# A change to a kernel

A Trainium2 kernel in raw Bass. Each change is traced through the code before it is run; then its result is given, and at the end why.

## The kernel

This version passes the check below. Parts that the changes do not touch are left out, as marked.

~~~python
from contextlib import ExitStack
import math
import numpy as np
import concourse.bass as bass
from concourse import mybir
P = 128
NB = 8
L = 512
D = 256
NT = L // P
KD = D // P
EPS = 1e-5
# ... lines 13 to 17 left out
I32 = mybir.dt.int32
U32 = mybir.dt.uint32
BF16 = mybir.dt.bfloat16
STAGES = (0, 1, 2, 3, 4, 5, 6, 7)
class Scope:
# ... lines 23 to 29 left out
    def sb(self, name, shape, dt=F32):
        return self.ctx.enter_context(self.nc.sbuf_tensor(f"{self.stage}_{name}", shape, dt))
    def ps(self, name, shape, dt=F32):
        return self.ctx.enter_context(self.nc.psum_tensor(f"{self.stage}_{name}", shape, dt))
    def sem(self, name):
        s = self.ctx.enter_context(self.nc.semaphore(f"{self.stage}_{name}"))
        self.sems.append(s)
        return s
    def clear(self):
        for s in self.sems:
            self.nc.sync.sem_clear(s)
        self.nc.all_engine_barrier(sem_only=True)
class Chain:
    def __init__(self, eng, sem):
        self.eng, self.sem, self.n = eng, sem, 0
    def link(self, ins):
        self.n += 1
        ins.then_inc(self.sem, 1)
        self.eng.wait_ge(self.sem, self.n)
# ... lines 49 to 52 left out
        self.xn = sc.sb("xn", [P, NT, D])
        self.xnT = sc.sb("xnT", [P, KD, L])
        self.stat = sc.sb("stat", [P, NT, 6])
        self.mv = sc.sb("mv", [P, NT, 2])
        self.rstd = sc.sb("rstd", [P, NT])
        self.ystat = sc.sb("ystat", [P, NT, 6])
        self.ymv = sc.sb("ymv", [P, NT, 2])
        self.yrstd = sc.sb("yrstd", [P, NT])
        self.ynm = sc.sb("ynm", [P, NT])
        self.yn = sc.sb("yn", [P, NT, D])
        self.x_in = sc.sem("x_in")
        self.xr_in = sc.sem("xr_in")
        self.var_ready = sc.sem("var_ready")
        self.rstd_ready = sc.sem("rstd_ready")
        self.xn_ready = sc.sem("xn_ready")
        self.xnT_ready = sc.sem("xnT_ready")
        self.y_var_ready = sc.sem("y_var_ready")
        self.y_scale_ready = sc.sem("y_scale_ready")
        self.yn_ready = sc.sem("yn_ready")
# ... lines 72 to 76 left out
def norm_in_vector(nc, dve, n, link):
    dve.wait_ge(n.x_in, 16)
    for t in range(NT):
        last = nc.vector.bn_stats(n.stat[:, t, :], n.x[:, t, :])
    link(last)
    for t in range(NT):
        last = nc.vector.bn_aggr(n.mv[:, t, :], n.stat[:, t, :])
# ... lines 84 to 88 left out
def norm_in_pool(nc, pool, n, eps):
    pool.wait_ge(n.var_ready, 1)
    nc.gpsimd.tensor_scalar(n.rstd[:, :], n.mv[:, :, 1], EPS, None, ALU.add).then_inc(n.rstd_ready, 1)
    pool.wait_ge(n.rstd_ready, 1)
    nc.gpsimd.tensor_tensor(n.rstd[:, :], n.rstd[:, :], eps.minus_half[:, 0:NT], ALU.pow).then_inc(n.rstd_ready, 1)
def norm_in_tensor(nc, pe, n, xT_ps, ident):
    for t in range(NT):
        pe.wait_ge(n.xn_ready, t + 1)
        for k in range(KD):
            last = nc.tensor.transpose(xT_ps[k][:, t * P:(t + 1) * P], n.xn[:, t, k * P:(k + 1) * P], ident[:, :])
    last.then_inc(n.xT_ps_ready, 1)
def norm_in_evacuate(nc, act, n, xT_ps):
    act.wait_ge(n.xT_ps_ready, 1)
    for k in range(KD):
        nc.scalar.activation(n.xnT[:, k, :], xT_ps[k][:, :], ACT.Copy).then_inc(n.xnT_ready, 1)
def norm_out_vector(nc, dve, n, link, y):
    for t in range(NT):
        last = nc.vector.bn_stats(n.ystat[:, t, :], y(t))
    link(last)
    for t in range(NT):
        last = nc.vector.bn_aggr(n.ymv[:, t, :], n.ystat[:, t, :])
    last.then_inc(n.y_var_ready, 1)
def norm_out_scalar(nc, act, n, y):
    act.wait_ge(n.y_scale_ready, 3)
    for t in range(NT):
        nc.scalar.activation(n.yn[:, t, :], y(t), ACT.Identity, bias=n.ynm[:, t:t + 1],
                             scale=n.yrstd[:, t:t + 1]).then_inc(n.yn_ready, 1)
def norm_out_pool(nc, pool, n, eps):
    pool.wait_ge(n.y_var_ready, 1)
    nc.gpsimd.tensor_scalar(n.yrstd[:, :], n.ymv[:, :, 1], EPS, None, ALU.add)
    nc.gpsimd.tensor_scalar(n.ynm[:, :], n.ymv[:, :, 0], -1.0, None, ALU.mult).then_inc(n.y_scale_ready, 1)
# ... lines 120 to 123 left out
    nc.gpsimd.tensor_tensor(n.ynm[:, :], n.ynm[:, :], n.yrstd[:, :], ALU.mult).then_inc(n.y_scale_ready, 1)
    pool.wait_ge(n.xr_in, 16)
    for t in range(NT):
        pool.wait_ge(n.yn_ready, t + 1)
        nc.gpsimd.tensor_tensor(n.yn[:, t, :], n.yn[:, t, :], n.xr[:, t, :], ALU.add).then_inc(n.x_out, 1)
def norm_out_store(sp, n, dst, b):
    sp.wait_ge(n.x_out, NT)
    sp.dma_start(rows(dst)[b], n.yn[:, :, :]).then_inc(n.x_stored, 16)
    sp.wait_ge(n.x_stored, 16)
def load_rows(sp, n, src, b):
    sp.dma_start(n.xr[:, :, :], rows(src)[(b + NB - 1) & (NB - 1)]).then_inc(n.xr_in, 16)
    sp.dma_start(n.x[:, :, :], rows(src)[(b + 1) & (NB - 1)]).then_inc(n.x_in, 16)
def last_norm(nc, sc, n, src, dst, c, y, dch):
    with nc.Block() as block:
        @block.sync
        def _(sp):
            sp.dma_start(n.xr[:, :, :], rows(src)[NB - 1]).then_inc(n.xr_in, 16)
            norm_out_store(sp, n, dst, NB - 1)
        @block.vector
        def _(dve):
            norm_out_vector(nc, dve, n, Chain(dve, dch).link, y)
        @block.scalar
        def _(act):
            norm_out_scalar(nc, act, n, y)
        @block.gpsimd
        def _(pool):
            norm_out_pool(nc, pool, n, c)
    sc.clear()
def first_norm(nc, sc, n, src, c, xT_ps, dch, y):
    with nc.Block() as block:
        @block.sync
        def _(sp):
            sp.dma_start(n.x[:, :, :], rows(src)[0]).then_inc(n.x_in, 16)
        @block.vector
        def _(dve):
            link = Chain(dve, dch).link
            for t in range(NT):
                last = nc.vector.memset(y(t), 0.0)
            link(last)
            norm_in_vector(nc, dve, n, link)
        @block.gpsimd
        def _(pool):
            norm_in_pool(nc, pool, n, c)
        @block.tensor
        def _(pe):
            norm_in_tensor(nc, pe, n, xT_ps, c.ident)
        @block.scalar
        def _(act):
            norm_in_evacuate(nc, act, n, xT_ps)
    sc.clear()
class Consts:
    pass
def constants(nc, ctx):
    c = Consts()
    c.ident = ctx.enter_context(nc.sbuf_tensor("ident", [P, P], F32))
    c.minus_half = ctx.enter_context(nc.sbuf_tensor("minus_half", [P, 64], F32))
# ... lines 180 to 186 left out
    with nc.Block() as block:
        @block.gpsimd
        def _(pool):
            nc.gpsimd.memset(c.ident[:, :], 0.0)
# ... lines 191 to 195 left out
            nc.gpsimd.memset(c.minus_half[:, :], -0.5).then_inc(const_done, 1)
            pool.wait_ge(const_done, 1)
            for ident in (c.ident, c.ident16):
                nc.gpsimd.affine_select(out=ident[:, :], in_=ident[:, :], compare_op=ALU.not_equal, fill=1.0,
# ... lines 200 to 203 left out
                                    base=0, pattern=[[1, P]], channel_multiplier=-1).then_inc(const_done, 1)
            pool.wait_ge(const_done, 5)
    return c
def norm_in_vector_stats(nc, dve, n, link):
    dve.wait_ge(n.x_in, 16)
    for t in range(NT):
        last = nc.vector.bn_stats(n.stat[:, t, :], n.x[:, t, :])
    link(last)
    for t in range(NT):
        last = nc.vector.bn_aggr(n.mv[:, t, :], n.stat[:, t, :])
    last.then_inc(n.var_ready, 1)
def norm_in_vector_scale(nc, dve, n):
    dve.wait_ge(n.rstd_ready, 2)
    for t in range(NT):
        nc.vector.tensor_scalar(n.xn[:, t, :], n.x[:, t, :], n.mv[:, t, 0:1], n.rstd[:, t:t + 1],
                                ALU.subtract, ALU.mult).then_inc(n.xn_ready, 1)
def scores_in(nc, act, b, z, lg, pL, first, second):
    act.wait_ge(z["lg_ps"], b + 1)
    part, at = (first, b) if b < NB // 2 else (second, b - NB // 2)
    nc.scalar.activation(lg[part, at * L:(at + 1) * L], pL[b % 2][part, :], ACT.Copy).then_inc(z["lg_ready"], 1)
def add_rows(nc, pool, b, ring, z, out, res):
    pool.wait_ge(z["sum_ready"], b + 1)
# ... lines 226 to 391 stand in the diff
    JH = H // P
    NE = E + 1
    T = NB * L
    TT = T // P
    TILES = T * TOP // P + E - 1
    W_ROW = D + 1
    RING = 4
    XRING = 8
    DEEP = 4
    BLANK = (TILES + 2) // 3
    slots_d = nc.dram_tensor("top2_slots", [TILES * P, W_ROW], F32, kind="Internal").ap()
    done_d = nc.dram_tensor("top2_done", [TOP * T + TILES * P, D], F32, kind="Internal").ap()
    with Scope(nc, "top2") as sc:
        w1 = sc.sb("w1", [P, NE * KD, H])
        w3 = sc.sb("w3", [P, NE * KD, H])
        w2 = sc.sb("w2", [P, NE * JH, D])
        wr = sc.sb("wr", [P, KD, E])
        xall = sc.sb("xall", [P, TT, W_ROW])
        xT_sh = sc.sb("xT_sh", [P, NB, KD * L])
        x_in = sc.sb("x_in", [P, 2, NT, D])
        flat_in = x_in[:, :, :, :].rearrange("p a t d -> p a (t d)")
        g, hT = (flat_in[:, i, :].rearrange("p (a l) -> p a l", a=2) for i in range(2))
        stat = sc.sb("stat", [P, 2, NT, 6])
        mv = sc.sb("mv", [P, 2, NT, 2])
        rstd = sc.sb("rstd", [P, 2, NT])
# ... lines 417 to 437 left out
        of_tile_i = sc.sb("of_tile_i", [P, TILES], I32)
        slot = [sc.sb(f"slot{i}", [P, TT], U32) for i in range(TOP)]
        token = sc.sb("token", [P, TT], U32)
        bank = [sc.ps(f"bank{k}", [P, L]) for k in range(8)]
        sems = ("w_in", "var_ready", "rstd_ready", "xn_ready", "xT_ps", "xT_ready", "r_ps", "max_ready",
                "exp_ready", "picked_ready", "rank_ps", "slot_ready", "id_ready", "tile_ready", "spare_in", "sent",
                "gu_ps", "g_ready", "h_ready", "y_ps", "sh_ready", "xg_ps", "xgT_ready", "t_gu_ps",
                "t_g_ready", "t_h_ready", "hT_ps", "hT_ready", "t_y_ps", "t_y_ready",
                "sum_ready", "y_var", "y_scale", "yn_ready", "x_out", "dch", "pch", "consts", "blank")
# ... lines 447 to 453 left out
        rows_of = lambda a: a.rearrange("(b p t) d -> b p t d", t=NT, p=P)
        rows_in = lambda a: a.rearrange("b (p t) d -> b p t d", t=NT)
        blanks = [(i * BLANK, min((i + 1) * BLANK, TILES), t.rearrange("p a d -> p (a d)")[:, 0:BLANK * W_ROW]
                   .rearrange("p (i d) -> p i d", d=W_ROW)) for i, t in enumerate((w1, w3, w2))]
# ... lines 458 to 472 left out
        with nc.Block() as block:
            @block.sync
            def _(sp):
                sp.dma_start(wr[:, :, :], w["L3_ffn_w_router"].rearrange("(k p) e -> p k e", p=P)).then_inc(wr_in, 16)
                for b in range(NB):
                    if b >= 2:
                        sp.wait_ge(z["xn_ready"], b - 1)
                    sp.dma_start(x_in[:, b % 2, :, :], rows_in(src)[b]).then_inc(x_ready[b % 2], 16)
# ... lines 481 to 515 left out
            def _(dve):
                link = Chain(dve, z["dch"]).link
                def stats(b):
# ... lines 519 to 525 left out
                def scale(b):
                    dve.wait_ge(z["rstd_ready"], 2 * (b + 1))
                    for t in range(NT):
                        last = nc.vector.tensor_scalar(xall[:, b * NT + t, 0:D], x_in[:, b % 2, t, :], mv[:, b % 2, t, 0:1],
                                                       rstd[:, b % 2, t:t + 1], ALU.subtract, ALU.mult)
                    last.then_inc(z["xn_ready"], 1)
# ... lines 532 to 598 left out
                def product(j):
                    dve.wait_ge(z["t_g_ready"], j + 1)
                    if j >= 2:
                        dve.wait_ge(z["hT_ps"], j - 1)
                    nc.vector.tensor_tensor(g[:, j % 2, :], g[:, j % 2, :], bank[2 + j % 2][:, :], ALU.mult)\
                        .then_inc(z["t_h_ready"], 1)
                def turned(j):
                    dve.wait_ge(z["hT_ps"], j + 1)
                    if j >= 2:
                        dve.wait_ge(z["t_y_ps"], j - 1)
                    nc.vector.tensor_copy(hT[:, j % 2, :], bank[4][:, :]).then_inc(z["hT_ready"], 1)
# ... lines 610 to 638 left out
            def _(act):
# ... lines 640 to 665 left out
                def out(j):
                    act.wait_ge(z["t_y_ps"], j + 1)
                    if j >= RING:
                        act.wait_ge(y_sent[j % RING], 16 * (j // RING))
                    nc.scalar.activation(y[:, j % RING, :], bank[6 + j % 2][:, 0:D], ACT.Copy).then_inc(z["t_y_ready"], 1)
# ... lines 671 to 683 left out
                for b in range(NB):
                    act.wait_ge(z["y_scale"], 3 * (b + 1))
                    for t in range(NT):
                        last = nc.scalar.activation(shared(b)[:, t, :], shared(b)[:, t, :], ACT.Identity,
                                                    bias=nm[:, b % 2, t:t + 1], scale=rstd[:, b % 2, t:t + 1])
                    last.then_inc(z["yn_ready"], 1)
            @block.tensor
            def _(pe):
# ... lines 692 to 764 left out
                def up(j):
# ... lines 766 to 775 left out
                def down(j):
# ... lines 777 to 796 left out
            def _(pool):
                def add_rows(b):
                    pool.wait_ge(z["yn_ready"], b + 1)
                    nc.gpsimd.tensor_tensor(xres[:, b, :, :], xres[:, b, :, :], shared(b), ALU.add).then_inc(z["x_out"], 1)
# ... lines 801 to 868 left out
def stage_mqa(nc, w, src, dst, c):
    DH = w["L1_attn_Wkv"].shape[1] // 2
    H = w["L1_attn_Wq"].shape[1] // DH
    SCALE = float(np.float32(1.0 / np.sqrt(DH)))
    units = [(h, q) for h in range(H) for q in range(NT)]
    with Scope(nc, "mqa") as sc:
# ... lines 875 to 894 left out
        pY = sc.ps("pY", [P, NT, D])
        w_in = sc.sem("w_in")
# ... lines 897 to 912 left out
        with nc.Fori(0, NB) as b:
            with nc.Block() as block:
                @block.sync
                def _(sp):
                    load_rows(sp, n, src, b)
                    norm_out_store(sp, n, dst, (b + NB - 1) & (NB - 1))
                @block.vector
                def _(dve):
                    link = Chain(dve, dch).link
                    norm_out_vector(nc, dve, n, link, lambda t: pY[:, t, :])
                    for i in range(H + 1):
                        dve.wait_ge(proj_ps, i + 1)
                        out, bias = (kT[:, :], bk[:, 0:1]) if i == 0 else (qT[:, i - 1, :], bq[:, i - 1:i])
# ... lines 926 to 941 left out
                    def evacuate(u):
# ... lines 943 to 958 left out
                def _(act):
# ... lines 960 to 963 left out
                    for u, (h, q) in enumerate(units):
# ... lines 965 to 967 left out
                        nc.scalar.activation(prob[:, u % 3, 0:(q + 1) * P], pS[u % 2][:, 0:(q + 1) * P], ACT.Exp,
                                             bias=nmax[:, u:u + 1], accum_out=rsum[:, u:u + 1]).then_inc(exp_ready, 1)
# ... lines 970 to 1039 left out
def stage_silu_mha(nc, w, src, dst, c):
    H = w["L2_attn_q_scale"].shape[0]
    DH = D // H
# ... lines 1043 to 1046 left out
    NG = H // G
    KS = 6 * DH
    QT = 2 * D // P
    MAX_RING, RING, BUF, LEAD = 2, 3, 8, 16
    max_units = [(0, 0, 4), (1, 0, 2), (1, 2, 2)] + [(q, h, 1) for q in (2, 3) for h in range(G)]
    weight_units = [(k, h, 1) for k in (0, 1) for h in range(G)] + [(2, 0, 2), (2, 2, 2), (3, 0, 4)]
    NU = len(weight_units)
# ... lines 1054 to 1057 left out
    HOLD = 2
# ... lines 1059 to 1098 left out
        wt = {s: sc.sb("w" + s, [P, KD, D]) for s in "qkv"}
# ... lines 1100 to 1103 left out
        xn = sc.sb("xn", [P, NT, D])
        xnT = sc.sb("xnT", [P, KD, L])
        stat = sc.sb("stat", [P, NT, 6])
        mv = sc.sb("mv", [P, NT, 2])
        rstd = sc.sb("rstd", [P, NT])
        ystat = sc.sb("ystat", [P, NT, 6])
        ymv = sc.sb("ymv", [P, NT, 2])
        yrstd = sc.sb("yrstd", [P, NT])
        ynm = sc.sb("ynm", [P, NT])
        yn = sc.sb("yn", [P, NT, D])
# ... lines 1114 to 1134 left out
        pX = [sc.ps(f"pX{k}", [P, L]) for k in range(2)]
# ... lines 1136 to 1147 left out
        x_in = [sc.sem(f"x_in{i}") for i in range(2)]
# ... lines 1149 to 1156 left out
        def turned(j):
            return pM[j % MAX_RING][KS:, 0:L // 2].bitcast(BF16)
# ... lines 1159 to 1167 left out
                def load_x(b):
                    if b >= 2:
                        sp.wait_ge(xn_done, 2 * (b - 1))
                    sp.dma_start(x[:, b % 2, :, :], rows(src)[b]).then_inc(x_in[b % 2], 16)
# ... lines 1172 to 1389 left out
                def evacuate(out, kind, b, i, fn=ACT.Copy):
                    act.wait_ge(x_ps, uses[kind, b, i] + 1)
                    return nc.scalar.activation(out, bank(kind, b, i)[:, :], fn)
# ... lines 1393 to 1444 left out
                def raw_y(b, i):
                    if b:
                        act.wait_ge(y_st, 16 * b)
                    evacuate(yn[:, 2 * i:2 * i + 2, :].rearrange("p t d -> p (t d)"), "y", b, i).then_inc(yn_ready, 1)
                def y_norm(b, i):
                    act.wait_ge(y_scale, 3 * (b + 1))
                    for t in (2 * i, 2 * i + 1):
                        last = nc.scalar.activation(yn[:, t, :], yn[:, t, :], ACT.Identity, bias=ynm[:, t:t + 1],
                                                    scale=yrstd[:, t:t + 1])
                    last.then_inc(yn_ready, 1)
# ... lines 1455 to 1571 left out
                        last = nc.tensor.transpose(turned(ring["turn", n])[:, q * P:(q + 1) * P], nmax16[:, q, :], c.ident16[:, :])
# ... lines 1573 to 1647 left out
                def rstds(b):
                    pool.wait_ge(var_ready, 2 * (b + 1))
                    nc.gpsimd.tensor_scalar(rstd[:, :], mv[:, :, 1], EPS, None, ALU.add).then_inc(rstd_ready, 1)
                    pool.wait_ge(rstd_ready, 2 * b + 1)
                    nc.gpsimd.tensor_tensor(rstd[:, :], rstd[:, :], c.minus_half[:, 0:NT], ALU.pow).then_inc(rstd_ready, 1)
# ... lines 1653 to 1671 left out
                def add_rows(b):
                    pool.wait_ge(yn_ready, 4 * (b + 1))
                    pool.wait_ge(xr_in, 16 * (b + 1))
                    nc.gpsimd.tensor_tensor(yn[:, :, :], yn[:, :, :], xr[:, :, :], ALU.add).then_inc(y_out, 1)
# ... lines 1676 to 1703 left out
def stage_mamba(nc, w, src, dst, c):
    DI, NS = w["L3_attn_A_log"].shape
    R = w["L3_attn_W_dt"].shape[0]
    CONV = w["L3_attn_W_conv"].shape[2]
# ... lines 1708 to 1712 left out
    NU = CT // PAIR * HALF
# ... lines 1714 to 1732 left out
        xn = sc.sb("xn", [P, NT, D])
        xnT = sc.sb("xnT", [P, KD, L])
        stat = sc.sb("stat", [P, NT, 6])
        mv = sc.sb("mv", [P, NT, 2])
        rstd = sc.sb("rstd", [P, NT])
        ystat = sc.sb("ystat", [P, NT, 6])
        ymv = sc.sb("ymv", [P, NT, 2])
        yrstd = sc.sb("yrstd", [P, NT])
        ynm = sc.sb("ynm", [P, NT])
        yn = sc.sb("yn", [P, NT, D])
# ... lines 1743 to 1754 left out
        pB = [sc.ps(f"pB{k}", [P, L]) for k in range(2)]
        pX = [sc.ps(f"pX{k}", [P, L]) for k in range(2)]
# ... lines 1757 to 1761 left out
        x_in, xr_in = ([sc.sem(f"{s}{i}") for i in range(2)] for s in ("x_in", "xr_in"))
        x_free = [sc.sem(f"x_free{i}") for i in range(2)]
        c_in = [sc.sem(f"c_in{i}") for i in range(RC)]
        y_st = sc.sem("y_st")
# ... lines 1766 to 2206 left out
                    nc.gpsimd.tensor_scalar(rstd[:, :], mv[:, :, 1], EPS, None, ALU.add).then_inc(z["rstd_ready"], 1)
# ... lines 2208 to 2245 left out
                    nc.gpsimd.tensor_scalar(ynm[:, :], ymv[:, :, 0], -1.0, None, ALU.mult).then_inc(z["y_scale"], 1)
# ... lines 2247 to 2250 left out
                    nc.gpsimd.tensor_tensor(ynm[:, :], ynm[:, :], yrstd[:, :], ALU.mult).then_inc(z["y_scale"], 1)
# ... lines 2252 to 2294 left out
    E, S, _, M = w["L1_ffn_W1"].shape
# ... lines 2296 to 2304 left out
    XR, WR, GR, YR, OR = 4, 5, 4, 4, 3
# ... lines 2306 to 2309 left out
    first, second = slice(0, E), slice(SECOND, ROWS)
# ... lines 2311 to 2315 left out
        xn = sc.sb("xn", [P, XR, NT, D])
        xnT = sc.sb("xnT", [P, 2, KD, L])
        stat = sc.sb("stat", [P, 2, NT, 6])
        mv = sc.sb("mv", [P, 2, NT, 2])
        rstd = sc.sb("rstd", [P, 2, NT])
# ... lines 2321 to 2341 left out
        hT = sc.sb("hT", [P, 2, S * MT, P])
# ... lines 2343 to 2359 left out
        x_in, w_in, o_in, o_st = (ring(s, n) for s, n in (("x_in", XR), ("w_in", WR), ("o_in", OR), ("o_st", OR)))
# ... lines 2361 to 2694 left out
    H = w["L0_attn_Wb"].shape[1]
# ... lines 2696 to 2721 left out
        wt = {s: sc.sb("w" + s, [P, KD, D]) for s in "qkvo"}
        wg = sc.sb("wg", [P, KD, P])
# ... lines 2724 to 2743 left out
        gate = sc.sb("gate", [P, 2, NCH, H, NG])
# ... lines 2745 to 2751 left out
        stat = sc.sb("stat", [P, 2, NT, 6])
        mv = sc.sb("mv", [P, 2, NT, 2])
        rstd = sc.sb("rstd", [P, 2, NT])
        ss = sc.sb("ss", [P, 4 * H])
        ystat = sc.sb("ystat", [P, 2, 6])
        ymv = sc.sb("ymv", [P, 2, 2])
        yrstd = sc.sb("yrstd", [P, 2])
        ynm = sc.sb("ynm", [P, 2])
# ... lines 2760 to 2768 left out
        x, xn, xnT, acc, sq2, v_t = (take(2, NT, D), take(2, NT, D), take(2, KD, L), take(2, KD, L), take(2, KD, L),
                                     take(KD, NCH, P))
# ... lines 2771 to 2774 left out
        uw, attn, attnT, og, otok, xtok, yn, sqo, oT = (
            take(4, 2 * D), take(2, H, P), take(3, H, P), take(2, 4, D), take(2, 4, D), take(2, 4, D), take(2, 2, D),
            take(4, D), take(2, KD, 2, P))
# ... lines 2778 to 2798 left out
        x_in, w_st, g_st, te_in, o_in, xr_in, y_st = (
            ring(s, 2) for s in ("x_in", "w_st", "g_st", "te_in", "o_in", "xr_in", "y_st"))
# ... lines 2801 to 2810 left out
        def rows_of(ap, hf, bb, first, n):
            return ap[HB * hf + bb].rearrange("(k i) d -> i k d", i=CH)[:, first:first + n, :]
# ... lines 2813 to 2879 left out
            def _(act):
                act.wait_ge(z["w_in"], 16 * LOADS)
                nc.scalar.activation(gtemp[:, :], gtemp[:, :], ACT.Exp, scale=-1.0).then_inc(z["setup"], 1)
# ... lines 2883 to 3675 left out
                        nc.gpsimd.tensor_scalar(ynm[:, :], ymv[:, :, 0], -1.0, None, ALU.mult).then_inc(z["y_scale"], 1)
# ... lines 3677 to 3680 left out
                        nc.gpsimd.tensor_tensor(ynm[:, :], ynm[:, :], yrstd[:, :], ALU.mult).then_inc(z["y_scale"], 1)
# ... lines 3682 to 3732 left out
        src = w["L0_attn_hidden_states"]
# ... lines 3734 to 3759 left out
~~~

## The check

Each version is built for the chip and then run in the instruction-level simulator with its race detector on. The run must end, and the outputs must be finite and agree with the reference within bounds. A version can fail by a data race, a semaphore race, a deadlock, NaN or inf, wrong values, a read of memory that it has not written, or a refusal by the build. The simulator fills memory that was never written with NaN and refuses most reads of bytes that still belong to an earlier tile.

## Change 1, to the kernel above

~~~diff
--- before.py
+++ after.py
@@ -226,166 +226,436 @@
     nc.gpsimd.tensor_tensor(out[:, b % ring, :, :], out[:, b % ring, :, :], res[:, b % ring, :, :], ALU.add)\
         .then_inc(z["o_done"], 1)
 def stage_tanh_mlp(nc, w, src, dst, c):
+    XR = 6
+    rows_of = lambda a: a.rearrange("b (p t) d -> b p t d", t=NT)
     with Scope(nc, "mlp") as sc:
-        n = Norm(sc)
         wt = [sc.sb(f"w{i}", [P, KD, D]) for i in range(3)]
         bias = sc.sb("bias", [P, D])
+        x = sc.sb("x", [P, XR, NT, D])
+        xn = sc.sb("xn", [P, NT, D])
+        xnT = sc.sb("xnT", [P, KD, L])
         hT = [sc.sb(f"hT{i}", [P, KD, L]) for i in range(2)]
-        y = sc.sb("y", [P, NT, D])
+        stat = sc.sb("stat", [P, NT, 6])
+        mv = sc.sb("mv", [P, NT, 2])
+        rstd = sc.sb("rstd", [P, NT])
+        ystat = sc.sb("ystat", [P, NT, 6])
+        ymv = sc.sb("ymv", [P, NT, 2])
+        yrstd = sc.sb("yrstd", [P, NT])
+        ynm = sc.sb("ynm", [P, NT])
+        yn = sc.sb("yn", [P, 2, NT, D])
+        pX = [sc.ps(f"pX{k}", [P, L]) for k in range(KD)]
         pA = [sc.ps(f"pA{k}", [P, L]) for k in range(KD)]
         pB = [sc.ps(f"pB{k}", [P, L]) for k in range(KD)]
         pY = sc.ps("pY", [P, NT, D])
-        w_in = sc.sem("w_in")
+        (w_in, var_ready, rstd_ready, xn_done, xT_ps, xnT_ready, a_ps, a_ready, b_ps, b_ready, c_ps, y_biased, y_tanh, y_var,
+         y_scale, yn_ready, y_out, dch) = (
+            sc.sem(s) for s in ("w_in", "var_ready", "rstd_ready", "xn_done", "xT_ps", "xnT_ready", "a_ps", "a_ready", "b_ps",
+                                "b_ready", "c_ps", "y_biased", "y_tanh", "y_var", "y_scale", "yn_ready", "y_out",
+                                "dch"))
+        x_in = [sc.sem(f"x_in{i}") for i in range(XR)]
+        y_st = [sc.sem(f"y_st{i}") for i in range(2)]
         with nc.Block() as block:
             @block.sync
             def _(sp):
+                def load_x(b):
+                    if b >= XR:
+                        sp.wait_ge(y_out, b - XR + 1)
+                    sp.dma_start(x[:, b % XR, :, :], rows_of(src)[b]).then_inc(x_in[b % XR], 16)
+                load_x(0)
                 for i, name in enumerate(("L0_ffn_weight", "L0_ffn_aux_weight1", "L0_ffn_aux_weight2")):
                     sp.dma_start(wt[i][:, :, :], w[name].rearrange("(k p) d -> p k d", p=P)).then_inc(w_in, 16)
                 sp.dma_start(bias[:, :], w["L0_ffn_bias"][None, :].to_broadcast([P, D])).then_inc(w_in, 16)
-                sp.wait_ge(w_in, 64)
-        h_ps = sc.sem("h_ps")
-        h_ready = sc.sem("h_ready")
-        yb_ready = sc.sem("yb_ready")
-        y_ready = sc.sem("y_ready")
-        dch = sc.sem("dch")
-        first_norm(nc, sc, n, src, c, pA, dch, lambda t: y[:, t, :])
-        with nc.Fori(0, NB) as b:
-            with nc.Block() as block:
-                @block.sync
-                def _(sp):
-                    load_rows(sp, n, src, b)
-                    norm_out_store(sp, n, dst, (b + NB - 1) & (NB - 1))
-                @block.vector
-                def _(dve):
-                    link = Chain(dve, dch).link
-                    norm_out_vector(nc, dve, n, link, lambda t: y[:, t, :])
-                    norm_in_vector(nc, dve, n, link)
-                    dve.wait_ge(h_ps, 3)
-                    dve.wait_ge(n.yn_ready, NT)
-                    for t in range(NT):
-                        nc.vector.tensor_tensor(y[:, t, :], pY[:, t, :], bias[:, :], ALU.add).then_inc(yb_ready, 1)
-                @block.scalar
-                def _(act):
-                    for i, ps in enumerate((pB, pA)):
-                        act.wait_ge(h_ps, i + 1)
+                for b in range(1, XR):
+                    load_x(b)
+                for b in range(NB):
+                    sp.wait_ge(y_out, b + 1)
+                    sp.dma_start(rows_of(dst)[b], yn[:, b % 2, :, :]).then_inc(y_st[b % 2], 16)
+                    if b + XR < NB:
+                        load_x(b + XR)
+                for i in range(2):
+                    sp.wait_ge(y_st[i], 16 * (NB // 2))
+            @block.vector
+            def _(dve):
+                link = Chain(dve, dch).link
+                def stats(b):
+                    dve.wait_ge(x_in[b % XR], 16 * (b // XR + 1))
+                    if b:
+                        dve.wait_ge(xn_done, b)
+                    for t in range(NT):
+                        last = nc.vector.bn_stats(stat[:, t, :], x[:, b % XR, t, :])
+                    link(last)
+                    for t in range(NT):
+                        last = nc.vector.bn_aggr(mv[:, t, :], stat[:, t, :])
+                    last.then_inc(var_ready, 1)
+                def scale(b):
+                    dve.wait_ge(rstd_ready, 2 * (b + 1))
+                    if b:
+                        dve.wait_ge(xT_ps, b)
+                    for t in range(NT):
+                        last = nc.vector.tensor_scalar(xn[:, t, :], x[:, b % XR, t, :], mv[:, t, 0:1], rstd[:, t:t + 1],
+                                                       ALU.subtract, ALU.mult)
+                    last.then_inc(xn_done, 1)
+                def biased(b):
+                    dve.wait_ge(c_ps, b + 1)
+                    if b >= 2:
+                        dve.wait_ge(y_st[b % 2], 16 * (b // 2))
+                    if b == 0:
+                        dve.wait_ge(w_in, 64)
+                    nc.vector.tensor_tensor(yn[:, b % 2, :, :], pY[:, :, :], bias[:, :].unsqueeze(1).to_broadcast([P, NT, D]),
+                                            ALU.add).then_inc(y_biased, 1)
+                def y_stats(b):
+                    dve.wait_ge(y_tanh, b + 1)
+                    if b:
+                        dve.wait_ge(y_scale, 3 * b)
+                    for t in range(NT):
+                        last = nc.vector.bn_stats(ystat[:, t, :], yn[:, b % 2, t, :])
+                    link(last)
+                    for t in range(NT):
+                        last = nc.vector.bn_aggr(ymv[:, t, :], ystat[:, t, :])
+                    last.then_inc(y_var, 1)
+                stats(0)
+                scale(0)
+                stats(1)
+                for i in range(NB + 4):
+                    if i + 1 < NB:
+                        scale(i + 1)
+                    if 0 <= i - 2 < NB:
+                        biased(i - 2)
+                    if 0 <= i - 3 < NB:
+                        y_stats(i - 3)
+                    if i + 2 < NB:
+                        stats(i + 2)
+            @block.scalar
+            def _(act):
+                def evacuate(out, ps, arrived, left, b):
+                    act.wait_ge(arrived, b + 1)
+                    for k in range(KD):
+                        last = nc.scalar.activation(out[:, k, :], ps[k][:, :], ACT.Copy)
+                    last.then_inc(left, 1)
+                def turned(b):
+                    if b:
+                        act.wait_ge(a_ps, b)
+                    evacuate(xnT, pX, xT_ps, xnT_ready, b)
+                def first(b):
+                    if b:
+                        act.wait_ge(b_ps, b)
+                    evacuate(hT[0], pA, a_ps, a_ready, b)
+                def second(b):
+                    if b:
+                        act.wait_ge(c_ps, b)
+                    evacuate(hT[1], pB, b_ps, b_ready, b)
+                def third(b):
+                    act.wait_ge(y_biased, b + 1)
+                    nc.scalar.activation(yn[:, b % 2, :, :], yn[:, b % 2, :, :], ACT.Tanh).then_inc(y_tanh, 1)
+                def y_norm(b):
+                    act.wait_ge(y_scale, 3 * (b + 1))
+                    for t in range(NT):
+                        last = nc.scalar.activation(yn[:, b % 2, t, :], yn[:, b % 2, t, :], ACT.Identity, bias=ynm[:, t:t + 1],
+                                                    scale=yrstd[:, t:t + 1])
+                    last.then_inc(yn_ready, 1)
+                turned(0)
+                for i in range(NB + 5):
+                    if i < NB:
+                        first(i)
+                    if i + 1 < NB:
+                        turned(i + 1)
+                    if 0 <= i - 1 < NB:
+                        second(i - 1)
+                    if 0 <= i - 3 < NB:
+                        y_norm(i - 3)
+                    if 0 <= i - 2 < NB:
+                        third(i - 2)
+            @block.tensor
+            def _(pe):
+                def turn(b):
+                    pe.wait_ge(xn_done, b + 1)
+                    if b:
+                        pe.wait_ge(xnT_ready, b)
+                    for k in range(KD):
+                        for t in range(NT):
+                            last = nc.tensor.transpose(pX[k][:, t * P:(t + 1) * P], xn[:, t, k * P:(k + 1) * P], c.ident[:, :])
+                    last.then_inc(xT_ps, 1)
+                def layer(i, b, a, ps, ready, used, done):
+                    pe.wait_ge(ready, b + 1)
+                    if b:
+                        pe.wait_ge(used, b)
+                    for m in range(KD):
                         for k in range(KD):
-                            nc.scalar.activation(hT[i][:, k, :], ps[k][:, :], ACT.Copy).then_inc(h_ready, 1)
-                    norm_out_scalar(nc, act, n, lambda t: y[:, t, :])
-                    act.wait_ge(yb_ready, NT)
-                    nc.scalar.activation(y[:, :, :], y[:, :, :], ACT.Tanh).then_inc(y_ready, 1)
-                    norm_in_evacuate(nc, act, n, pA)
-                @block.tensor
-                def _(pe):
-                    for i, (a, ps) in enumerate(((n.xnT, pB), (hT[0], pA))):
-                        if i == 1:
-                            pe.wait_ge(h_ready, KD)
-                        for m in range(KD):
-                            for k in range(KD):
-                                last = nc.tensor.matmul(ps[m][:, :], wt[i][:, k, m * P:(m + 1) * P], a[:, k, :],
-                                                        start=(k == 0), stop=(k == KD - 1))
-                        last.then_inc(h_ps, 1)
-                    pe.wait_ge(h_ready, 2 * KD)
+                            last = nc.tensor.matmul(ps[m][:, :], wt[i][:, k, m * P:(m + 1) * P], a[:, k, :],
+                                                    start=(k == 0), stop=(k == KD - 1))
+                    last.then_inc(done, 1)
+                def out(b):
+                    pe.wait_ge(b_ready, b + 1)
+                    if b:
+                        pe.wait_ge(y_biased, b)
                     for t in range(NT):
                         for k in range(KD):
                             last = nc.tensor.matmul(pY[:, t, :], hT[1][:, k, t * P:(t + 1) * P], wt[2][:, k, :],
                                                     start=(k == 0), stop=(k == KD - 1))
-                    last.then_inc(h_ps, 1)
-                    norm_in_tensor(nc, pe, n, pA, c.ident)
-                @block.gpsimd
-                def _(pool):
-                    norm_out_pool(nc, pool, n, c)
-                    norm_in_pool(nc, pool, n, c)
-            sc.clear()
-        last_norm(nc, sc, n, src, dst, c, lambda t: y[:, t, :], dch)
+                    last.then_inc(c_ps, 1)
+                turn(0)
+                pe.wait_ge(w_in, 64)
+                for i in range(NB + 2):
+                    if i < NB:
+                        layer(0, i, xnT, pA, xnT_ready, a_ready, a_ps)
+                    if i + 1 < NB:
+                        turn(i + 1)
+                    if 0 <= i - 1 < NB:
+                        layer(1, i - 1, hT[0], pB, a_ready, b_ready, b_ps)
+                    if 0 <= i - 2 < NB:
+                        out(i - 2)
+            @block.gpsimd
+            def _(pool):
+                def rstds(b):
+                    pool.wait_ge(var_ready, b + 1)
+                    nc.gpsimd.tensor_scalar(rstd[:, :], mv[:, :, 1], EPS, None, ALU.add).then_inc(rstd_ready, 1)
+                    pool.wait_ge(rstd_ready, 2 * b + 1)
+                    nc.gpsimd.tensor_tensor(rstd[:, :], rstd[:, :], c.minus_half[:, 0:NT], ALU.pow).then_inc(rstd_ready, 1)
+                def y_scales(b):
+                    pool.wait_ge(y_var, b + 1)
+                    if b:
+                        pool.wait_ge(yn_ready, b)
+                    nc.gpsimd.tensor_scalar(yrstd[:, :], ymv[:, :, 1], EPS, None, ALU.add)
+                    nc.gpsimd.tensor_scalar(ynm[:, :], ymv[:, :, 0], -1.0, None, ALU.mult).then_inc(y_scale, 1)
+                    pool.wait_ge(y_scale, 3 * b + 1)
+                    nc.gpsimd.tensor_tensor(yrstd[:, :], yrstd[:, :], c.minus_half[:, 0:NT], ALU.pow).then_inc(y_scale, 1)
+                    pool.wait_ge(y_scale, 3 * b + 2)
+                    nc.gpsimd.tensor_tensor(ynm[:, :], ynm[:, :], yrstd[:, :], ALU.mult).then_inc(y_scale, 1)
+                def add_rows(b):
+                    pool.wait_ge(yn_ready, b + 1)
+                    nc.gpsimd.tensor_tensor(yn[:, b % 2, :, :], yn[:, b % 2, :, :], x[:, b % XR, :, :], ALU.add).then_inc(y_out, 1)
+                rstds(0)
+                rstds(1)
+                for i in range(NB + 4):
+                    if i + 2 < NB:
+                        rstds(i + 2)
+                    if 0 <= i - 3 < NB:
+                        y_scales(i - 3)
+                        add_rows(i - 3)
+        sc.clear()
 def stage_int_swiglu(nc, w, src, dst, c):
     H = w["L2_ffn_w_gate"].shape[1]
     JH = H // P
-    scale = float(np.float32(1.0 / 127.0))
+    NU = NB * JH
+    XR = 4
+    scale_w = float(np.float32(1.0 / 127.0))
+    rows_of = lambda a: a.rearrange("b (p t) d -> b p t d", t=NT)
     with Scope(nc, "isw") as sc:
-        n = Norm(sc)
-        raw = sc.sb("raw", [P, KD * H], I32)
-        wg = sc.sb("wg", [P, KD, H])
-        wu = sc.sb("wu", [P, KD, H])
-        wd = sc.sb("wd", [P, JH, D])
+        sources = [(s, w["L2_ffn_w_" + s]) for s in ("gate", "up", "down")]
+        raw = sc.sb("raw", [P, 3, KD * H], I32)
+        wt = {s: sc.sb("w_" + s, [P, KD * H]) for s, _ in sources}
+        wg, wu = (wt[s][:, :].rearrange("p (k d) -> p k d", k=KD) for s in ("gate", "up"))
+        wd = wt["down"][:, :].rearrange("p (k d) -> p k d", k=JH)
+        x = sc.sb("x", [P, XR, NT, D])
+        xn = sc.sb("xn", [P, NT, D])
+        xnT = sc.sb("xnT", [P, 2, KD, L])
+        stat = sc.sb("stat", [P, NT, 6])
+        mv = sc.sb("mv", [P, NT, 2])
+        rstd = sc.sb("rstd", [P, NT])
+        ystat = sc.sb("ystat", [P, NT, 6])
+        ymv = sc.sb("ymv", [P, NT, 2])
+        yrstd = sc.sb("yrstd", [P, NT])
+        ynm = sc.sb("ynm", [P, NT])
+        yn = sc.sb("yn", [P, 2, NT, D])
         g = sc.sb("g", [P, 2, L])
-        hT = sc.sb("hT", [P, JH, L])
+        hT = sc.sb("hT", [P, 2, L])
         pX = [sc.ps(f"pX{k}", [P, L]) for k in range(KD)]
         pG = [sc.ps(f"pG{k}", [P, L]) for k in range(2)]
         pU = [sc.ps(f"pU{k}", [P, L]) for k in range(2)]
-        pY = sc.ps("pY", [P, NT, D])
-        w_in, w_ready = sc.sem("w_in"), sc.sem("w_ready")
-        gu_ps, g_ready, h_ready, y_ps, dch = (sc.sem(s) for s in ("gu_ps", "g_ready", "h_ready", "y_ps", "dch"))
-        sources = ((wg, w["L2_ffn_w_gate"]), (wu, w["L2_ffn_w_up"]), (wd, w["L2_ffn_w_down"]))
+        pY = [sc.ps(f"pY{k}", [P, L]) for k in range(2)]
+        (w_ready, var_ready, rstd_ready, xn_done, xT_ps, xnT_ready, gu_ps, g_ready, h_ready, down_ps, y_raw, y_var, y_scale,
+         yn_ready, y_out, dch) = (
+            sc.sem(s) for s in ("w_ready", "var_ready", "rstd_ready", "xn_done", "xT_ps", "xnT_ready", "gu_ps", "g_ready",
+                                "h_ready", "down_ps", "y_raw", "y_var", "y_scale", "yn_ready", "y_out", "dch"))
+        x_in = [sc.sem(f"x_in{i}") for i in range(XR)]
+        y_st = [sc.sem(f"y_st{i}") for i in range(2)]
+        w_in = [sc.sem(f"w_in{i}") for i in range(3)]
+        def y_at(b, t):
+            return yn[:, b % 2, t, :]
         with nc.Block() as block:
             @block.sync
             def _(sp):
-                for i, (t, a) in enumerate(sources):
-                    if i:
-                        sp.wait_ge(w_ready, i)
-                    sp.dma_start(raw[:, :].rearrange("p (k d) -> p k d", d=a.shape[1]),
-                                 a.rearrange("(k p) d -> p k d", p=P)).then_inc(w_in, 16)
+                def load_x(b):
+                    if b >= XR:
+                        sp.wait_ge(y_out, b - XR + 1)
+                    sp.dma_start(x[:, b % XR, :, :], rows_of(src)[b]).then_inc(x_in[b % XR], 16)
+                load_x(0)
+                for i, (s, a) in enumerate(sources):
+                    sp.dma_start(raw[:, i, :].rearrange("p (k d) -> p k d", d=a.shape[1]),
+                                 a.rearrange("(k p) d -> p k d", p=P)).then_inc(w_in[i], 16)
+                for b in range(1, XR):
+                    load_x(b)
+                for b in range(NB):
+                    sp.wait_ge(y_out, b + 1)
+                    sp.dma_start(rows_of(dst)[b], yn[:, b % 2, :, :]).then_inc(y_st[b % 2], 16)
+                    if b + XR < NB:
+                        load_x(b + XR)
+                for i in range(2):
+                    sp.wait_ge(y_st[i], 16 * (NB // 2))
             @block.vector
             def _(dve):
-                for i, (t, a) in enumerate(sources):
-                    dve.wait_ge(w_in, 16 * (i + 1))
-                    nc.vector.tensor_scalar(t[:, :, :].rearrange("p k d -> p (k d)"), raw[:, :], scale, None,
-                                            ALU.mult).then_inc(w_ready, 1)
-                dve.wait_ge(w_ready, 3)
+                link = Chain(dve, dch).link
+                def weights(i):
+                    dve.wait_ge(w_in[i], 16)
+                    nc.vector.tensor_scalar(wt[sources[i][0]][:, :], raw[:, i, :], scale_w, None, ALU.mult).then_inc(w_ready, 1)
+                def stats(b):
+                    dve.wait_ge(x_in[b % XR], 16 * (b // XR + 1))
+                    if b:
+                        dve.wait_ge(xn_done, b)
+                    for t in range(NT):
+                        last = nc.vector.bn_stats(stat[:, t, :], x[:, b % XR, t, :])
+                    link(last)
+                    for t in range(NT):
+                        last = nc.vector.bn_aggr(mv[:, t, :], stat[:, t, :])
+                    last.then_inc(var_ready, 1)
+                def scale(b):
+                    dve.wait_ge(rstd_ready, 2 * (b + 1))
+                    if b:
+                        dve.wait_ge(xT_ps, b)
+                    for t in range(NT):
+                        last = nc.vector.tensor_scalar(xn[:, t, :], x[:, b % XR, t, :], mv[:, t, 0:1], rstd[:, t:t + 1],
+                                                       ALU.subtract, ALU.mult)
+                    last.then_inc(xn_done, 1)
+                def product(u):
+                    dve.wait_ge(g_ready, u + 1)
+                    if u >= 2:
+                        dve.wait_ge(down_ps, u - 1)
+                    nc.vector.tensor_tensor(hT[:, u % 2, :], g[:, u % 2, :], pU[u % 2][:, :], ALU.mult).then_inc(h_ready, 1)
+                def y_stats(b):
+                    dve.wait_ge(y_raw, 2 * (b + 1))
+                    if b:
+                        dve.wait_ge(y_scale, 3 * b)
+                    for t in range(NT):
+                        last = nc.vector.bn_stats(ystat[:, t, :], y_at(b, t))
+                    link(last)
+                    for t in range(NT):
+                        last = nc.vector.bn_aggr(ymv[:, t, :], ystat[:, t, :])
+                    last.then_inc(y_var, 1)
+                stats(0)
+                scale(0)
+                weights(0)
+                weights(1)
+                stats(1)
+                weights(2)
+                for u in range(NU):
+                    b, j = u // JH, u % JH
+                    product(u)
+                    if j == 0 and b + 1 < NB:
+                        scale(b + 1)
+                    elif j == 1 and b:
+                        y_stats(b - 1)
+                    elif j == JH - 1 and b + 2 < NB:
+                        stats(b + 2)
+                y_stats(NB - 1)
+            @block.scalar
+            def _(act):
+                def turned(b):
+                    act.wait_ge(xT_ps, b + 1)
+                    if b >= 2:
+                        act.wait_ge(gu_ps, JH * (b - 1))
+                    for k in range(KD):
+                        last = nc.scalar.activation(xnT[:, b % 2, k, :], pX[k][:, :], ACT.Copy)
+                    last.then_inc(xnT_ready, 1)
+                def raw_y(b):
+                    act.wait_ge(down_ps, JH * (b + 1))
+                    if b >= 2:
+                        act.wait_ge(y_st[b % 2], 16 * (b // 2))
+                    for i in range(2):
+                        nc.scalar.activation(yn[:, b % 2, 2 * i:2 * i + 2, :].rearrange("p t d -> p (t d)"), pY[i][:, :],
+                                             ACT.Copy).then_inc(y_raw, 1)
+                def y_norm(b):
+                    act.wait_ge(y_scale, 3 * (b + 1))
+                    for t in range(NT):
+                        last = nc.scalar.activation(y_at(b, t), y_at(b, t), ACT.Identity, bias=ynm[:, t:t + 1],
+                                                    scale=yrstd[:, t:t + 1])
+                    last.then_inc(yn_ready, 1)
+                turned(0)
+                for u in range(NU):
+                    b, j = u // JH, u % JH
+                    act.wait_ge(gu_ps, u + 1)
+                    if u >= 2:
+                        act.wait_ge(h_ready, u - 1)
+                    nc.scalar.activation(g[:, u % 2, :], pG[u % 2][:, :], ACT.Silu).then_inc(g_ready, 1)
+                    if j == 1 and b:
+                        raw_y(b - 1)
+                    elif j == 3 and b:
+                        y_norm(b - 1)
+                    elif j == 4 and b + 1 < NB:
+                        turned(b + 1)
+                raw_y(NB - 1)
+                y_norm(NB - 1)
+            @block.tensor
+            def _(pe):
+                def turn(b):
+                    pe.wait_ge(xn_done, b + 1)
+                    if b:
+                        pe.wait_ge(xnT_ready, b)
+                    for k in range(KD):
+                        for t in range(NT):
+                            last = nc.tensor.transpose(pX[k][:, t * P:(t + 1) * P], xn[:, t, k * P:(k + 1) * P], c.ident[:, :])
+                    last.then_inc(xT_ps, 1)
+                def up(u):
+                    b, j = u // JH, u % JH
+                    if j == 0:
+                        pe.wait_ge(xnT_ready, b + 1)
+                    if u == 0:
+                        pe.wait_ge(w_ready, 2)
+                    if u >= 2:
+                        pe.wait_ge(h_ready, u - 1)
+                    for wt_, ps in ((wg, pG), (wu, pU)):
+                        for k in range(KD):
+                            last = nc.tensor.matmul(ps[u % 2][:, :], wt_[:, k, j * P:(j + 1) * P], xnT[:, b % 2, k, :],
+                                                    start=(k == 0), stop=(k == KD - 1))
+                    last.then_inc(gu_ps, 1)
+                def down(u):
+                    b, j = u // JH, u % JH
+                    if u == 0:
+                        pe.wait_ge(w_ready, 3)
+                    if j == 0 and b:
+                        pe.wait_ge(y_raw, 2 * b)
+                    pe.wait_ge(h_ready, u + 1)
+                    for t in range(NT):
+                        last = nc.tensor.matmul(pY[t // 2][:, t % 2 * D:(t % 2 + 1) * D], hT[:, u % 2, t * P:(t + 1) * P],
+                                                wd[:, j, :], start=(j == 0 and t % 2 == 0), stop=(j == JH - 1),
+                                                skip_group_check=True)
+                    last.then_inc(down_ps, 1)
+                turn(0)
+                for u in range(NU):
+                    b, j = u // JH, u % JH
+                    up(u)
+                    if j == 3 and b + 1 < NB:
+                        turn(b + 1)
+                    if u:
+                        down(u - 1)
+                down(NU - 1)
+            @block.gpsimd
+            def _(pool):
+                def rstds(b):
+                    pool.wait_ge(var_ready, b + 1)
+                    nc.gpsimd.tensor_scalar(rstd[:, :], mv[:, :, 1], EPS, None, ALU.add).then_inc(rstd_ready, 1)
+                    pool.wait_ge(rstd_ready, 2 * b + 1)
+                    nc.gpsimd.tensor_tensor(rstd[:, :], rstd[:, :], c.minus_half[:, 0:NT], ALU.pow).then_inc(rstd_ready, 1)
+                def y_scales(b):
+                    pool.wait_ge(y_var, b + 1)
+                    if b:
+                        pool.wait_ge(yn_ready, b)
+                    nc.gpsimd.tensor_scalar(yrstd[:, :], ymv[:, :, 1], EPS, None, ALU.add)
+                    nc.gpsimd.tensor_scalar(ynm[:, :], ymv[:, :, 0], -1.0, None, ALU.mult).then_inc(y_scale, 1)
+                    pool.wait_ge(y_scale, 3 * b + 1)
+                    nc.gpsimd.tensor_tensor(yrstd[:, :], yrstd[:, :], c.minus_half[:, 0:NT], ALU.pow).then_inc(y_scale, 1)
+                    pool.wait_ge(y_scale, 3 * b + 2)
+                    nc.gpsimd.tensor_tensor(ynm[:, :], ynm[:, :], yrstd[:, :], ALU.mult).then_inc(y_scale, 1)
+                def add_rows(b):
+                    pool.wait_ge(yn_ready, b + 1)
+                    nc.gpsimd.tensor_tensor(yn[:, b % 2, :, :], yn[:, b % 2, :, :], x[:, b % XR, :, :], ALU.add).then_inc(y_out, 1)
+                rstds(0)
+                rstds(1)
+                for b in range(1, NB + 1):
+                    if b + 1 < NB:
+                        rstds(b + 1)
+                    y_scales(b - 1)
+                    add_rows(b - 1)
         sc.clear()
-        first_norm(nc, sc, n, src, c, pX, dch, lambda t: pY[:, t, :])
-        with nc.Fori(0, NB) as b:
-            with nc.Block() as block:
-                @block.sync
-                def _(sp):
-                    load_rows(sp, n, src, b)
-                    norm_out_store(sp, n, dst, (b + NB - 1) & (NB - 1))
-                @block.vector
-                def _(dve):
-                    link = Chain(dve, dch).link
-                    norm_out_vector(nc, dve, n, link, lambda t: pY[:, t, :])
-                    for j in range(JH):
-                        dve.wait_ge(g_ready, j + 1)
-                        nc.vector.tensor_tensor(hT[:, j, :], g[:, j % 2, :], pU[j % 2][:, :], ALU.mult)\
-                            .then_inc(h_ready, 1)
-                    norm_in_vector(nc, dve, n, link)
-                @block.scalar
-                def _(act):
-                    norm_out_scalar(nc, act, n, lambda t: pY[:, t, :])
-                    for j in range(JH):
-                        act.wait_ge(gu_ps, j + 1)
-                        if j >= 2:
-                            act.wait_ge(h_ready, j - 1)
-                        nc.scalar.activation(g[:, j % 2, :], pG[j % 2][:, :], ACT.Silu).then_inc(g_ready, 1)
-                    norm_in_evacuate(nc, act, n, pX)
-                @block.tensor
-                def _(pe):
-                    def down(j):
-                        if j == 0:
-                            pe.wait_ge(n.yn_ready, NT)
-                        pe.wait_ge(h_ready, j + 1)
-                        for t in range(NT):
-                            last = nc.tensor.matmul(pY[:, t, :], hT[:, j, t * P:(t + 1) * P], wd[:, j, :],
-                                                    start=(j == 0 and t % 2 == 0), stop=(j == JH - 1),
-                                                    skip_group_check=True)
-                        return last
-                    for j in range(JH):
-                        if j >= 2:
-                            pe.wait_ge(h_ready, j - 1)
-                        for wt, ps in ((wg, pG), (wu, pU)):
-                            for k in range(KD):
-                                last = nc.tensor.matmul(ps[j % 2][:, :], wt[:, k, j * P:(j + 1) * P], n.xnT[:, k, :],
-                                                        start=(k == 0), stop=(k == KD - 1))
-                        last.then_inc(gu_ps, 1)
-                        if j >= 1:
-                            down(j - 1)
-                    down(JH - 1).then_inc(y_ps, 1)
-                    norm_in_tensor(nc, pe, n, pX, c.ident)
-                @block.gpsimd
-                def _(pool):
-                    norm_out_pool(nc, pool, n, c)
-                    norm_in_pool(nc, pool, n, c)
-            sc.clear()
-        last_norm(nc, sc, n, src, dst, c, lambda t: pY[:, t, :], dch)
 def stage_moe_top2(nc, w, src, dst, c):
     E, H = w["L3_ffn_w1"].shape[0], w["L3_ffn_w1"].shape[2]
     TOP = 2
~~~

### Trace

1. Hunk list.
 - `stage_tanh_mlp`: the Fori loop and `Norm` go. One Block holds unrolled pipelines. New are the x ring of 6, `yn` ring of 2, single `xn`, `xnT`, `stat`, `mv`, `rstd`; PSUM `pX`, `pA`, `pB`, `pY`; semaphore rings `x_in[6]`, `y_st[2]`.
 - `stage_int_swiglu`: same shape, with units u = (b, j). `raw` has three slots, `x` ring 4, `xnT` and `hT` rings 2, `pY` two banks, `w_in[3]`.

2. PSUM and SBUF space. In the MLP, `pX`, `pA`, `pB` are 2 banks each; `pY` is 4·256·4 = 4096 bytes, 2 banks: 8. In swiglu four pairs of [P, 512] fp32 make 8. The Trainium skill gives 8 banks of 2 KiB per partition, so both fill it exactly. MLP SBUF is x 24 KiB, yn 8, hT 8, weights 6, xn and xnT 8, plus small tiles: far below the limit. Swiglu depends on H, which is not printed; with H = 1024, `raw` and weights take 24 KiB each, others about 44 KiB.

3. MLP input norm. Can `stats(1)` overwrite `mv` while `scale(0)` reads it? `dve.wait_ge(xn_done, b)` with b = 1 needs the last scale instruction of batch 0. `rstds(1)` rewrites `rstd` after `var_ready` 2, which follows that same wait. For b = 5, `scale(5)` needs `rstd_ready` 12 and `xT_ps` 5, so turn(4) has read `xn`. The Pool pow waits `rstd_ready` 2b+1. The bn_stats to bn_aggr dependency on DVE passes through `link(last)`. All closed.

4. MLP layers. `turn(b)` rewrites `pX` after `xnT_ready` b. `turned(b)` rewrites `xnT` after `a_ps` b. `layer(0)` rewrites `pA` after `a_ready` b. `first(b)` rewrites `hT[0]` after `b_ps` b. `layer(1)` rewrites `pB` after `b_ready` b; `second(b)` rewrites `hT[1]` after `c_ps` b; `out(b)` rewrites `pY` after `y_biased` b. Every reuse has its reader's count. The increments sit on the last instruction of a FIFO engine, or on the last MATMUL, and matmuls complete in program order.

5. `pY` in the MLP has two column groups per bank, each with a start. Does t=1's start destroy t=0? Its k loop is finished by then, and the start clears bits, not data. The numbers stand.

6. MLP output. `biased(b)` writes `yn[b%2]`; for b = 2 it waits `y_st[0]` 16, for b = 7 `y_st[1]` 48, i.e. stores 1, 3, 5. Then `y_biased`, `y_tanh`, `y_var`, `y_scale`, `yn_ready`, `y_out` carry yn through DVE, ACT, DVE, Pool, ACT, Pool and SP. `y_scales(b)` waits `yn_ready` b before rewriting `ynm`, `yrstd`; `y_stats(b)` waits `y_scale` 3b before `ymv`. The un-incremented `yrstd` add precedes the `ynm` instruction; each Pool core runs them in order, so the wait on 3b+1 covers both. The add operand `bias[:, :].unsqueeze(1).to_broadcast([P, NT, D])` is an SBUF step-0 view, `pY` the only PSUM input, fp32 output to SBUF: legal for VectorE.

7. Does the MLP order deadlock? At trip i, PE `layer(0,i)` needs `turned(i)`, from ACT trip i−1. `turn(i+1)` needs `scale(i+1)`, first on DVE in trip i, which needs `rstds(i+1)` from Pool trip i−1. ACT `first(i)` waits `b_ps` i, given by `layer(1,i-1)` in PE trip i, which needs only ACT's trip i−1. DVE `biased(i-2)` needs `out(i-2)`, which needs `second(i-2)` of ACT trip i−1. ACT `y_norm(i-3)` needs Pool trip i, which needs `stats(i+2)` and `y_stats(i-3)` of DVE trip i; `y_stats` needs `third(i-3)` of ACT trip i−1. `third(i-2)` comes last. No cycle. Trip 0: scale(1) follows stats(1). Last: third(7) at i=9, y_norm(7) and add_rows(7) at i=10, within 13 and 12 trips.

8. x ring and DMA semaphores. `load_x(6)` waits `y_out` 1, so add_rows(0) has read slot 0, and earlier readers precede it. `x_in[0]` then has 16 already consumed by stats(0), so 32 means load 6 alone. Two stores on one `y_st` are separated by `biased`'s wait. `w_in` is awaited only at its full 64, by PE and DVE. At the end SP waits 64 on each `y_st` before `sc.clear()`.

9. Swiglu weights. Each DMA has its own `w_in[i]` and raw slot. `up(0)` waits `w_ready` 2, `down(0)` waits 3. The views divide KD·H = JH·D elements, so `wd` fits.

10. Swiglu units. `up(u)` rewrites `pG`, `pU` after `h_ready` u−1, that is product(u−2), which itself followed Silu(u−2). Silu(u) rewrites `g[u%2]` on the same count. product(u) rewrites `hT[u%2]` after `down_ps` u−1, so down(u−2) has read it. `turned(b)` rewrites `xnT[b%2]` after `gu_ps` JH·(b−1), all units of batch b−2.

11. `down` accumulates over j with two halves per bank. At j=0, t=0 starts and clears the bank's bits; t=1 has no start and overwrites; later j add. `y_raw` 2b guards the next start. Copies of `pY[i]` land in rows 2i, 2i+1, matching `t // 2` and `t % 2`.

12. Swiglu deadlock. At (b,1), DVE `y_stats(b-1)` waits ACT `raw_y(b-1)`, after Silu(b,1), on down(b−1,JH−1), which PE issued at (b,0) after up. PE down(b,0) at trip (b,1) waits the same `raw_y`, whose inputs precede it. At (b,3) PE `turn(b+1)` needs `scale(b+1)` from DVE (b,0), needing Pool loop b's `rstds(b+1)`, which follows y_norm(b−2) of ACT (b−1,3). ACT turned(b+1) at j=4 follows. Pool loop 8 and tails finish batch 7 after `down(NU - 1)`. The `raw_y(7)` store wait is 48, met by stores 1, 3, 5.

13. One dependence stays open: the `j == 4` branch needs JH of at least 5, and H is not printed. With JH of 4, up(1,0) would never get `xnT_ready` 2. The code's separate slots for j = 3 and j = 4 are no proof.

14. Row layout: `rows_of` is used for both load and store, so a token permutation cancels; every operation here is per token. The residual reads the same x slot.

15. Forecast: no fault follows from the printed lines. The riskiest new access is the single `mv`/`rstd` pair rewritten a batch ahead, closed by `dve.wait_ge(xn_done, b)`. The remaining risk is the unseen H. A pass is expected.

Verdict before the run: it passes the check (chance of passing: 87 in 100).

### Result

The version passed the check. It also gave the right result on a Trainium2 chip.

## Why change 1 passed

A near version failed with a semaphore race:

~~~text
SemaphoreRace: Activation (I-22004) waits for semaphore $250 isw_y_st >= 16, which can be met by SP (I-21517) (incremented it to 16) and also by SP (I-21521) (incremented it to 32): on hardware the wait may pass after either.
~~~

From that version to this one (the hunks that bear on the fault; 3 others are left out):

~~~diff
--- before.py
+++ after.py
@@ -463,8 +465,9 @@
         pY = [sc.ps(f"pY{k}", [P, L]) for k in range(2)]
         (w_ready, var_ready, rstd_ready, xn_done, xT_ps, xnT_ready, gu_ps, g_ready, h_ready, down_ps, y_raw, y_var, y_scale,
-         yn_ready, y_out, y_st, dch) = (
+         yn_ready, y_out, dch) = (
             sc.sem(s) for s in ("w_ready", "var_ready", "rstd_ready", "xn_done", "xT_ps", "xnT_ready", "gu_ps", "g_ready",
-                                "h_ready", "down_ps", "y_raw", "y_var", "y_scale", "yn_ready", "y_out", "y_st", "dch"))
+                                "h_ready", "down_ps", "y_raw", "y_var", "y_scale", "yn_ready", "y_out", "dch"))
         x_in = [sc.sem(f"x_in{i}") for i in range(XR)]
+        y_st = [sc.sem(f"y_st{i}") for i in range(2)]
         w_in = [sc.sem(f"w_in{i}") for i in range(3)]
         def y_at(b, t):
@@ -485,8 +488,9 @@
                 for b in range(NB):
                     sp.wait_ge(y_out, b + 1)
-                    sp.dma_start(rows_of(dst)[b], yn[:, b % 2, :, :]).then_inc(y_st, 16)
+                    sp.dma_start(rows_of(dst)[b], yn[:, b % 2, :, :]).then_inc(y_st[b % 2], 16)
                     if b + XR < NB:
                         load_x(b + XR)
-                sp.wait_ge(y_st, 16 * NB)
+                for i in range(2):
+                    sp.wait_ge(y_st[i], 16 * (NB // 2))
             @block.vector
             def _(dve):
@@ -556,5 +560,5 @@
                     act.wait_ge(down_ps, JH * (b + 1))
                     if b >= 2:
-                        act.wait_ge(y_st, 16 * (b - 1))
+                        act.wait_ge(y_st[b % 2], 16 * (b // 2))
                     for i in range(2):
                         nc.scalar.activation(yn[:, b % 2, 2 * i:2 * i + 2, :].rearrange("p t d -> p (t d)"), pY[i][:, :],
~~~

The easiest break was `yn` slot reuse in `stage_int_swiglu`. On ACT, `y_norm(1)` runs at unit (2,3) and `raw_y(2)` only at (3,1). Store 1 can therefore be issued before `raw_y(2)` passes its wait.

In the near version both stores incremented one `y_st`, and `raw_y(2)` waited for 16. The message shows that: $250 `isw_y_st >= 16` could be met by SP I-21517 (to 16) or by SP I-21521 (to 32). These are likely stores 0 and 1, and I-22004 is likely the first copy of `raw_y(2)`; the message does not name them so.

This version increments `y_st[b % 2]` and waits `16 * (b // 2)`. Slot 0 receives stores 0, 2, 4, 6. Store 2 needs `y_out` 3, hence `add_rows(2)`, which follows `raw_y(2)`. So one store per semaphore is in flight before each wait.

The deciding rule is in the message. The Trainium skill's DMA page gives the chip reason: two DMAs in flight on one semaphore can fill the count together, before the earlier has finished. A chip run of the near version: not run.

The MLP differs. There `biased(2)` precedes `y_stats(1)` on DVE in trip 4, so store 1 could not precede that wait; its split closes no race seen in the printed lines.

The trace in hindsight. The forecast was right. Step 1 has one slip without effect: it lists the MLP's `pA`, `pB` and `pY` as new, but the diff leaves those lines unchanged and adds only `pX`. Step 6 comes nearest to the deciding guard with "for b = 2 it waits `y_st[0]` 16", but in the MLP. Step 8 separates stores by "`biased`'s wait", again MLP only. For swiglu, step 12 counts 48 for `raw_y(7)` correctly (16 × 3, stores 1, 3, 5) without asking whether another store could meet the wait. Step 15 picked `mv`/`rstd` as riskiest, whose guard does hold, and missed the near version's spot. Steps 2 and 13 rested on the unprinted H; the pass settles that JH is at least 5, since with JH of 4 `turned(1)` would never run.

To carry over. When a store ring replaces a serial store, check for each slot-free wait whether the next store can already be issued on the same semaphore before that wait has passed and before the stores it counts have completed. If it can, give each slot its own semaphore and recount the waits per slot.
